# A change to a kernel

A Trainium2 kernel in raw Bass. Each change is traced through the code before it is run; then its result is given, and at the end why.

## The inputs

From the reference program:

~~~python
kernel_name = 'mk_seq_postln_d1_jaxref_r8_9eb48a'
~~~

The reference program's inputs, by name, type and shape:

~~~text
L0_attn_hidden_states: float32 [16, 256, 256]
L0_attn_qkv_w: float32 [6144, 256]
L0_attn_out_w: float32 [256, 2048]
L0_attn_gate_w: float32 [2048, 256]
L0_attn_norm_w: float32 [2048]
L0_ffn_gate_w: float32 [256, 64]
L0_ffn_bias: float32 [64]
L0_ffn_w_gate: float32 [64, 256, 96]
L0_ffn_w_up: float32 [64, 256, 96]
L0_ffn_w_down: float32 [64, 96, 256]
L0_ffn_ws_gate: float32 [256, 96]
L0_ffn_ws_up: float32 [256, 96]
L0_ffn_ws_down: float32 [96, 256]
~~~

## The kernel

This version passes the check below. Parts that the changes do not touch are left out, as marked.

~~~python
import concourse.bass as bass
from concourse import mybir
from contextlib import ExitStack
F32 = mybir.dt.float32
F16 = mybir.dt.float16
U32 = mybir.dt.uint32
ALU = mybir.AluOpType
ACT = mybir.ActivationFunctionType
P = 128
SEQS, T, HID = 16, 256, 256
TOK = SEQS * T
HEADS, HD = 32, 64
INNER = HEADS * HD
QH = 4
NQ = HEADS // QH
STEPS = SEQS * NQ
NT = T // P
# ... lines 18 to 20 left out
W_SCALE = 1024.0
EPS = 1e-5
EXP, TOPK, GROUPS, TOPG, FF = 64, 6, 8, 4, 96
CAP = 2 * ((2 * 128) * TOPK // EXP)
ROUTE_SCALE = 2.5
PAIRS = EXP // 2
ROW = HID + EXP
BANDS = 112
BAND = 64
NEG = -1e30
REGIONS = 2
FAR = 16384.0
# ... lines 33 to 36 left out
PAIR_W = 2 * 2 * NC * FF + 2 * HID
FIN = 2
FINALS = TOK // P // FIN
FACT = 4
UNIT_EARLY = 3
# ... lines 42 to 48 stand in the diff
def split_ranges(quad):
    n = PARTS if quad < EARLY else 2
    return [(i * (PARTS * PART // n), (i + 1) * (PARTS * PART // n)) for i in range(n)]
def parts_split(quad, part):
    before = sum(len(split_ranges(i)) + 1 for i in range(quad))
    return before + part * len(split_ranges(quad)) // PARTS + 1
def wait(eng, sem, value):
    if not (isinstance(value, int) and value <= 0):
        eng.wait_ge(sem, value)
def wait_apart(eng, passed, *waits):
    for sem, v in waits:
        wait(eng, sem, v)
    eng.sem_inc(passed, 1)
class Chain:
    def __init__(self, eng, sem, before, passed=None):
        self.eng, self.sem, self.before, self.n, self.passed = eng, sem, before, 0, passed
# ... lines 65 to 70 stand in the diff
            wait_apart(self.eng, self.passed, (self.sem, self.before + self.n))
def block_kernel(nc, x, xT, wprep, normw, decay, eye, tri, w_router, bias2, w_shared, w_shared_down,
                 w_experts, w_down, slot_consts, dummy_rows, out):
    grows = nc.dram_tensor("gather_rows", (TOK, ROW), F32, kind="Internal").ap()
    sums = nc.dram_tensor("sums", (REGIONS * TOK + 3 * P, HID), F32, kind="Internal").ap()
# ... lines 76 to 80 left out
    ids_t = nc.dram_tensor("slot_ids", (PAIRS, 2, CAP), F32, kind="Internal").ap()
    rows_t = grows.rearrange("(b t p) n -> b p t n", t=NT, p=P)
    out_t = out.rearrange("(c p k) n -> c p k n", p=P, k=FIN)
    with ExitStack() as ctx:
        def sb(name, shape, dt=F32):
            return ctx.enter_context(nc.sbuf_tensor(f"sb_{name}", shape, dt))
        def sem(name):
            return ctx.enter_context(nc.semaphore(name))
# ... lines 89 to 97 left out
        xn = sb("xn", [P, NT, HID])
# ... lines 99 to 108 left out
        S = sb("S", [P, QH, T + P])
        Sh = sb("Sh", [P, QH, T + P], F16)
        Sl = sb("Sl", [P, QH, T + P], F16)
        y32 = sb("y32", [P, 2 * T])
# ... lines 113 to 120 stand in the diff
        mhalf = sb("mhalf", [P, FIN])
        st6 = sb("st6", [P, 2, FIN, 6])
# ... lines 123 to 128 stand in the diff
        xr = sb("xr", [P, NT, ROW])
        in_xr = xr[:, :, :].rearrange("p t n -> p (t n)")
        wsh = in_xr[:, 0:NC * 2 * FF].rearrange("p (c n) -> p c n", c=NC)
# ... lines 132 to 134 left out
        wr = sb("wr", [P, NC, EXP])
        wshh = sb("wshh", [P, NC, 2 * FF], F16)
        wshl = sb("wshl", [P, NC, 2 * FF], F16)
        wsd = sb("wsd", [FF, HID])
        b2 = sb("b2", [P, NT, EXP])
        ident = sb("ident", [P, P])
        triu = sb("triu", [P, T], F16)
        ones = sb("ones", [P, 1])
        th = sb("th", [P, NT, EXP])
        sc = sb("sc", [P, NT, EXP])
        scb = sb("scb", [P, NT, EXP])
        top = sb("top", [P, NT * GROUPS, 8])
        gs = sb("gs", [P, NT, 2 * GROUPS])
        g8 = sb("g8", [P, NT, 8])
        grep = sb("grep", [P, NT, 2 * GROUPS])
        uns = sb("uns", [P, NT, GROUPS])
        masked = sb("masked", [P, NT, EXP])
        t8 = sb("t8", [P, NT, 8])
# ... lines 153 to 155 left out
        wsum = sb("wsum", [P, NT])
        wrec = sb("wrec", [P, NT])
        cumb = sb("cumb", [EXP, T + CAP])
        carry = sb("carry", [EXP, 1])
        vals = sb("vals", [EXP, CAP])
        found = sb("found", [EXP, CAP], U32)
        foundf = sb("foundf", [EXP, CAP])
        pen = sb("pen", [EXP, CAP])
        cand = sb("cand", [EXP, CAP])
        ids = sb("ids", [EXP, BAND])
# ... lines 166 to 169 left out
        first = sb("first", [EXP, 1])
# ... lines 171 to 210 left out
        pA, pB, pC, pO = [ctx.enter_context(nc.psum_tensor(n, [P, 512], F32)) for n in ("pA", "pB", "pC", "pO")]
        pS = ctx.enter_context(nc.psum_tensor("pS", [P, QH, 512], F32))
        pT, pH, pHT, pDn = [pA, pS[:, 0, :]], [pB, pS[:, 1, :]], [pC, pC], [pS[:, 2, :], pS[:, 3, :]]
        pGU, pUD = [pA, pS[:, 0, :]], [pS[:, 2, :], pS[:, 3, :]]
        s_dve_passed, s_pool_passed = sem("s_dve_passed"), sem("s_pool_passed")
# ... lines 216 to 222 left out
        s_decay = [sem(f"s_decay{i}") for i in range(2)]
# ... lines 224 to 231 left out
        s_S = sem("s_S")
        s_Sm = sem("s_Sm")
        s_Sh, s_Sl = sem("s_Sh"), sem("s_Sl")
        s_vh, s_vl = sem("s_vh"), sem("s_vl")
        s_C = sem("s_C")
# ... lines 237 to 243 stand in the diff
        s_ln1 = sem("s_ln1")
        s_z = sem("s_z")
# ... lines 246 to 252 stand in the diff
        s_x1h, s_x1l = sem("s_x1h"), sem("s_x1l")
        s_x1s = sem("s_x1s")
        s_x1r = sem("s_x1r")
        s_un = [sem(f"s_un{i}") for i in range(2)]
# ... lines 257 to 263 stand in the diff
        s_ids, s_idp, s_idx = sem("s_ids"), sem("s_idp"), sem("s_idx")
        s_slots = sem("s_slots")
        s_ring = [sem(f"s_ring{i}") for i in range(RING)]
# ... lines 267 to 282 left out
        HALVES = [(0, T), (T, T + P)]
        UP_AT = {2 + 6 * i: UNITS_AHEAD + i for i in range(SEQS - UNITS_AHEAD)}
        DOWN_AT = {p + 2: j for p, j in UP_AT.items()}
        def has(g):
            return not isinstance(g, int) or 0 <= g < STEPS
# ... lines 288 to 295 left out
        def behind(b):
            return not (isinstance(b, int) and b == 0)
        @block.sync
        def _(sp):
# ... lines 300 to 303 left out
            def load_decays(Q):
                wait(sp, s_decay[Q % 2], 16 * (Q // 2))
                sp.dma_start(D[:, Q, :], decay[Q]).then_inc(s_decay[Q % 2], 16)
# ... lines 307 to 327 left out
            sp.dma_start(sums[UNITS_AHEAD * T:TOK, :].rearrange("(p r) m -> p r m", p=P),
                         zeros[:, :].unsqueeze(1).broadcast_to([P, (TOK - UNITS_AHEAD * T) // P, HID])).then_inc(s_zero, 16)
# ... lines 330 to 389 left out
        def _(pe):
            def group(dst, terms, **kw):
                for i, (a, m) in enumerate(terms):
                    last = nc.tensor.matmul(dst, a, m, start=(i == 0), stop=(i == len(terms) - 1), **kw)
                return last
# ... lines 395 to 406 left out
            def weights_split(b, q, part):
                if isinstance(b, int) and b == 0:
                    pe.wait_ge(s_wl, parts_split(q, part))
            def project_q(b, q, g):
# ... lines 411 to 413 left out
                wait(pe, s_ve, g)
                transposed(b, q, pA, lambda c: c * 256).then_inc(s_q, 1)
            def project_k(b, q, g):
                weights_split(b, q, 1)
                wait(pe, s_ge, g)
# ... lines 419 to 431 left out
            def scores(q, h):
                pe.wait_ge(s_ql, h + 1)
                pe.wait_ge(s_kl, h + 1)
                wait(pe, s_Sm, 2 * h)
                i = q % 2
                products = [(kh[i], qh[i]), (kl[i], qh[i]), (kh[i], ql[i])]
                for u in range(2):
# ... lines 439 to 443 left out
                    last.then_inc(s_S, 1)
            def attention(q, h):
                pe.wait_ge(s_Sl, h + 1)
                pe.wait_ge(s_vl, h + 1)
                wait(pe, s_sq, h)
                wait(pe, s_y, h)
# ... lines 450 to 460 left out
            def output(b, q, h):
# ... lines 462 to 464 left out
                for u in range(2):
                    for t in range(NT):
                        for n, (w, y) in enumerate(PASSES):
                            last = nc.tensor.matmul(
                                pO[:, t * HID:(t + 1) * HID], (yh, yl)[y][:, u * T + t * P:u * T + (t + 1) * P],
                                Wo[:, w, q, u * HID:(u + 1) * HID], start=(q == 0 and u == 0 and t == 0 and n == 0),
                                stop=(q == NQ - 1 and u == 1 and n == 2), skip_group_check=True)
                last.then_inc(s_D, 1)
            def bank_free(attended):
                wait(pe, s_sq, attended)
                wait(pe, s_y, attended)
            def sum_squares(b, attended):
# ... lines 477 to 483 stand in the diff
                pe.wait_ge(s_x1, b)
                for t in range(NT):
                    for c in range(NC):
                        last = nc.tensor.transpose(pC[:, c * T + t * P:c * T + (t + 1) * P],
                                                   xr[:, t, c * P:(c + 1) * P], ident[:, :])
                last.then_inc(s_T, 1)
            def router(b):
                pe.wait_ge(s_x1T, b)
                for t in range(NT):
                    last = group(pC[:, t * EXP:(t + 1) * EXP],
                                 [(x1T[:, c, t * P:(t + 1) * P], wr[:, c, :]) for c in range(NC)])
                last.then_inc(s_r, 1)
            def count(b, attended):
                bank_free(attended)
                pe.wait_ge(s_mask, b)
                nc.tensor.matmul(pC[0:EXP, 0:T], mask[:, 0, :], triu[:, 0:T], start=True, stop=False)
                nc.tensor.matmul(pC[0:EXP, P:T], mask[:, 1, :], triu[:, 0:P], start=False, stop=True).then_inc(s_cum, 1)
            def unit_gate_up(j):
# ... lines 502 to 504 left out
                if j == 1:
                    pe.wait_ge(s_Sm, 2 * STEPS)
# ... lines 507 to 510 left out
                if j < UNITS_AHEAD:
                    wait(pe, s_uact, j - 1)
# ... lines 513 to 521 left out
            def unit_down(j):
                pe.wait_ge(s_ush, j + 1)
                if j < UNITS_AHEAD:
                    wait(pe, s_uev, j - 1)
# ... lines 526 to 537 left out
            def step(b, q):
                g = b * NQ + q
                tail = isinstance(b, int) and b == SEQS
                if tail and q >= 2:
# ... lines 542 to 549 left out
                    if q == 5:
                        pe.wait_ge(s_th, b)
# ... lines 552 to 653 left out
        def _(act):
            def split_weights(Q, parts=range(PARTS + 1)):
                i = Q % 2
                if Q > 0 and 0 in parts:
                    act.wait_ge(s_stage[i], 16 * (Q // 2 + 1))
                for n, (a, z_) in enumerate(split_ranges(Q)):
                    if n not in parts:
                        continue
                    if Q == 0:
                        act.wait_ge(s_part[n], 16)
                    nc.scalar.activation(Wv[:, 0, Q, a:z_], stage[:, i, a:z_], ACT.Copy, scale=W_SCALE).then_inc(s_wh, 1)
                if PARTS not in parts:
                    return
                if Q == 0:
                    act.wait_ge(s_stage[i], 16)
                    act.wait_ge(s_nw, 1)
                for u in range(2):
                    a = QW + GW + u * HID
                    last = nc.scalar.activation(Wo[:, 0, Q, u * HID:(u + 1) * HID], stage[:, i, a:a + HID],
                                                ACT.Copy, scale=nw[:, 2 * Q + u:2 * Q + u + 1])
                last.then_inc(s_wh, 1)
            def act_q(q, g):
                act.wait_ge(s_q, g + 1)
                wait(act, s_ql, g)
                wait(act, s_S, 2 * (g - 1))
                bank = pA[:, :].rearrange("p (u n) -> p u n", u=2)
                nc.scalar.activation(q32[:, :, :], bank, ACT.Silu, scale=1 / W_SCALE)
                nc.scalar.activation(qh[q % 2][:, :, :], bank, ACT.Silu, scale=1 / W_SCALE).then_inc(s_qe, 1)
            def act_k(q, g):
                act.wait_ge(s_k, g + 1)
                wait(act, s_kl, g)
                bank = pB[:, :].rearrange("p (u n) -> p u n", u=2)
                nc.scalar.activation(k32[:, :, :], bank, ACT.Silu, scale=1 / W_SCALE)
                nc.scalar.activation(kh[q % 2][:, :, :], bank, ACT.Silu, scale=1 / W_SCALE).then_inc(s_ke, 1)
            def act_v(q, g):
                act.wait_ge(s_v, g + 1)
                wait(act, s_vl, g)
                nc.scalar.activation(v32[:, :, :].rearrange("p t n -> p (t n)"), pA[:, :], ACT.Silu,
                                     scale=1 / W_SCALE).then_inc(s_ve, 1)
            def high_v(q, g):
                act.wait_ge(s_ve, g + 1)
                wait(act, s_C, g - 1)
                nc.scalar.activation(vh[q % 2][:, :, :], v32[:, :, :], ACT.Copy).then_inc(s_vh, 1)
            def high_S(h, i):
                act.wait_ge(s_Sm, 2 * h + i + 1)
                wait(act, s_C, h)
                a, z_ = HALVES[i]
                nc.scalar.activation(Sh[:, :, a:z_], S[:, :, a:z_], ACT.Copy).then_inc(s_Sh, 1)
            def act_gate(q, g):
                act.wait_ge(s_g, g + 1)
                wait(act, s_y, g - 1)
# ... lines 705 to 711 stand in the diff
                wait(act, s_D, h)
                nc.scalar.activation(yh[:, :], y32[:, :], ACT.Copy).then_inc(s_yh, 1)
            def unit_inner(j):
                act.wait_ge(s_ugu, j + 1)
                wait(act, s_udn, j - 1)
                bank = pGU[j % 2] if j < UNITS_AHEAD else pO
                nc.scalar.activation(us[0:FF, j % 2, :], bank[0:FF, 0:T], ACT.Silu, scale=1 / W_SCALE)
                nc.scalar.activation(uu[0:FF, j % 2, :], bank[0:FF, T:2 * T], ACT.Copy, scale=1 / W_SCALE).then_inc(s_uact, 1)
            def unit_store(j):
                act.wait_ge(s_udn, j + 1)
                wait(act, s_ust[j % UEV], 16 * (j // UEV))
                nc.scalar.activation(ue[j % UEV], pUD[j % 2][:, :], ACT.Copy).then_inc(s_uev, 1)
                act.wait_ge(s_uev, j + 1)
                act.dma_start(shared_t[j], ue[j % UEV].rearrange("p (t n) -> p t n", t=NT)).then_inc(s_ust[j % UEV], 16)
            def unit_keep(j):
                act.wait_ge(s_udn, j + 1)
                nc.scalar.activation(late_sh[j - UNITS_AHEAD], pO[:, :].rearrange("p (k n) -> p k n", k=FIN),
# ... lines 729 to 734 stand in the diff
                nc.scalar.activation(x1T[:, :, :].rearrange("p c n -> p (c n)"), pC[:, :], ACT.Copy)
                nc.scalar.activation(x1hl[:, 0, :, :].rearrange("p c n -> p (c n)"), pC[:, :], ACT.Copy).then_inc(s_x1T, 1)
            def evacuate_router(b):
                act.wait_ge(s_r, b)
                nc.scalar.activation(th[:, :, :].rearrange("p t n -> p (t n)"), pC[:, 0:NT * EXP], ACT.Tanh,
                                     scale=0.5).then_inc(s_th, 1)
            def step(b, q):
                g = b * NQ + q
                tail = isinstance(b, int) and b == SEQS
                early = isinstance(b, int) and b == 0 and q + 1 < EARLY
                if isinstance(b, int) and b == 0 and EARLY <= q + 1 < NQ:
                    split_weights(q + 1)
                if has(g):
# ... lines 748 to 765 stand in the diff
                if has(g):
# ... lines 767 to 776 stand in the diff
                if tail and q == 4:
                    evacuate_x1(b)
# ... lines 779 to 784 stand in the diff
            act.wait_ge(s_xin, 16)
            nc.scalar.activation(xh[:, 0:NC * T], xs[:, :], ACT.Copy).then_inc(s_xh, 1)
            split_weights(0)
            sequences(act, step)
            for u in TAIL[NQ].split():
                unit(u)
            def evacuate(p):
                act.wait_ge(s_mT, p + 1)
                wait(act, s_mgu, p - 1)
                bank = pT[p % 2][:, :].rearrange("p (c n) -> p c n", c=4)
                nc.scalar.activation(xgT[:, p % 2, :, :], bank[:, 0:NC, 0:BANDS], ACT.Copy).then_inc(s_xgT, 1)
            def inner(p):
                act.wait_ge(s_mgu, p + 1)
                wait(act, s_mh, p - 1)
                nc.scalar.activation(mhs[:, p % 2, :], pH[p % 2][0:BANDS, 0:FF], ACT.Silu).then_inc(s_mhs, 1)
            def evacuate_inner(p):
                act.wait_ge(s_mht, p + 1)
                wait(act, s_md, p - 1)
                nc.scalar.activation(mhT[:, p % 2, :], pHT[p % 2][0:FF, 0:BANDS + CAP], ACT.Copy).then_inc(s_mhT, 1)
# ... lines 804 to 815 left out
            for c in range(FINALS):
                act.wait_ge(s_nm, c + 1)
                for k in range(FIN):
                    last = nc.scalar.activation(fin[c][:, 1, k, :], fin[c][:, 0, k, :], ACT.Identity,
                                                scale=frs[:, c % FACT, k:k + 1], bias=nmr[:, c % FACT, k:k + 1])
# ... lines 821 to 824 left out
        def _(dve):
            def split_weights(Q, parts=range(PARTS + 1)):
                i = Q % 2
                for n, (a, z_) in enumerate(split_ranges(Q)):
                    if n not in parts:
                        continue
                    dve.wait_ge(s_wh, parts_split(Q, 0) + n)
                    nc.vector.scalar_tensor_tensor(Wv[:, 1, Q, a:z_], stage[:, i, a:z_], W_SCALE, Wv[:, 0, Q, a:z_],
                                                   ALU.mult, ALU.subtract).then_inc(s_wl, 1)
                if PARTS not in parts:
                    return
                dve.wait_ge(s_wh, parts_split(Q, PARTS))
                for u in range(2):
                    a = QW + GW + u * HID
                    cols = slice(u * HID, (u + 1) * HID)
                    last = nc.vector.scalar_tensor_tensor(Wo[:, 1, Q, cols], stage[:, i, a:a + HID],
                                                          nw[:, 2 * Q + u:2 * Q + u + 1], Wo[:, 0, Q, cols],
                                                          ALU.mult, ALU.subtract)
                last.then_inc(s_wl, 1)
            def gate(q, h):
                dve.wait_ge(s_C, h + 1)
                dve.wait_ge(s_ge, h + 1)
                wait(dve, s_yl, h)
                nc.vector.scalar_tensor_tensor(y32[:, :], gt[q % 2][:, :], 1.0, pC[:, :], ALU.add, ALU.mult).then_inc(s_y, 1)
            def low_y(h):
                dve.wait_ge(s_yh, h + 1)
                nc.vector.tensor_tensor(yl[:, :], y32[:, :], yh[:, :], ALU.subtract).then_inc(s_yl, 1)
            def low_q(q, g):
                dve.wait_ge(s_qe, g + 1)
                nc.vector.tensor_tensor(ql[q % 2][:, :, :], q32[:, :, :], qh[q % 2][:, :, :], ALU.subtract).then_inc(s_ql, 1)
# ... lines 855 to 868 stand in the diff
            def low_v(q, g):
                dve.wait_ge(s_vh, g + 1)
                wait(dve, s_C, g - 1)
                nc.vector.tensor_tensor(vl[q % 2][:, :, :], v32[:, :, :], vh[q % 2][:, :, :], ALU.subtract).then_inc(s_vl, 1)
            def norm_sums(b):
                f = (2 * W_SCALE) ** 2
                dve.wait_ge(s_ss, b)
                nc.vector.tensor_scalar(ssv[:, :], pC[:, 0:NT], f / INNER, f * EPS, ALU.mult, ALU.add).then_inc(s_sse, 1)
            def residual(b):
# ... lines 878 to 880 left out
                for t in range(NT):
                    last = nc.vector.scalar_tensor_tensor(z[:, t, :], pO[:, t * HID:(t + 1) * HID], rstd1[:, t:t + 1], xn[:, t, :], ALU.mult, ALU.add)
                last.then_inc(s_z, 1)
            def statistics(b):
                chain = Chain(dve, s_ln1, LN1_LINKS * (b - 1), s_dve_passed)
                dve.wait_ge(s_z, b + 1)
# ... lines 887 to 975 stand in the diff
                    dve.wait_ge(s_const, 16 * 8)
# ... lines 977 to 1029 stand in the diff
                    nc.vector.scalar_tensor_tensor(wshl[:, :, :], wsh, W_SCALE, wshh[:, :, :], ALU.mult,
                                                   ALU.subtract).then_inc(s_wshl, 1)
                if isinstance(b, int) and b == SEQS and q == 3:
                    for a in (wo, mh):
# ... lines 1034 to 1042 stand in the diff
            dve.wait_ge(s_nwin, 16)
# ... lines 1044 to 1052 stand in the diff
            last.then_inc(s_ids, 1)
            dve.wait_ge(s_idp, 1)
            nc.vector.tensor_copy(gidx[:, :], pC[0:BANDS, 0:PAIRS])
            nc.vector.tensor_copy(slotf[:, :], pO[0:BANDS, 0:PAIRS]).then_inc(s_idx, 1)
            def find_doubles():
                dve.wait_ge(s_idx, 1)
                dve.wait_ge(s_idb, 16)
                mine = slotf[BAND:BANDS, :].unsqueeze(2).broadcast_to([CAP, PAIRS, CAP])
                nc.vector.tensor_tensor(same[BAND:BANDS, :, :], same[BAND:BANDS, :, :], mine, ALU.is_equal).then_inc(s_same, 1)
                dve.wait_ge(s_same, 1)
                nc.vector.tensor_reduce(twice[BAND:BANDS, :], same[BAND:BANDS, :, :], mybir.AxisListType.X, ALU.add).then_inc(s_twice, 1)
# ... lines 1064 to 1068 left out
            def evacuate(p):
# ... lines 1070 to 1072 left out
                nc.vector.tensor_copy(wo[:, p % OUTBUF, :], pDn[p % 2][0:BANDS, 0:HID]).then_inc(s_wo, 1)
            for p in range(PAIRS + 2):
                if p < PAIRS:
                    dve.wait_ge(s_mhs, p + 1)
                    wait(dve, s_mht, p - 1)
# ... lines 1078 to 1088 left out
            for c in range(FINALS + 2):
                if c < FINALS:
# ... lines 1091 to 1093 left out
                    nc.vector.tensor_tensor(fin[c][:, 0, :, :], fin[c][:, 0, :, :], fin[c][:, 1, :, :], ALU.add).then_inc(s_fadd, 1)
# ... lines 1095 to 1102 left out
                if c >= 2:
                    i = (c - 2) % FACT
                    dve.wait_ge(s_frs, c - 1)
                    nc.vector.scalar_tensor_tensor(nmr[:, i, :], fmv[:, i, :, 0], -1.0, frs[:, i, :],
                                                   ALU.mult, ALU.mult).then_inc(s_nm, 1)
                if 1 <= c <= FINALS:
                    dve.wait_ge(s_fag, c)
                    nc.vector.tensor_scalar(vv[:, :], fmv[:, (c - 1) % FACT, :, 1], EPS, None, ALU.add).then_inc(s_fv, 1)
# ... lines 1111 to 1116 left out
        def _(pool):
            def split_tokens(b):
                at = (b % 2) * (NC * T)
                waits = [(s_xin, 16 * (b + 1))]
                if not (isinstance(b, int) and b < 2):
                    waits.append((s_g, NQ * (b - 1)))
                wait_apart(pool, s_pool_passed, *waits)
                nc.gpsimd.tensor_copy(xh[:, bass.ds(at, NC * T)], xs[:, :]).then_inc(s_xh, 1)
# ... lines 1125 to 1139 stand in the diff
            def step(b, q):
                g = b * NQ + q
                last_b = isinstance(b, int) and b == SEQS
                if behind(b) and q == 2:
                    pool.wait_ge(s_sse, b)
                    nc.gpsimd.tensor_tensor(rstd1[:, :], ssv[:, :], mhalf[:, 0:NT], ALU.pow).then_inc(s_rstd1, 1)
                    if last_b:
                        unit_product(3)
                if behind(b) and q == 3:
                    pool.wait_ge(s_var, b)
                    nc.gpsimd.tensor_tensor(rstd2[:, 0:NT], vv[:, 0:NT], mhalf[:, 0:NT], ALU.pow).then_inc(s_rstd2, 1)
                if has(g - 2):
                    add_squares(b, (q - 2) % NQ, g - 2)
                if last_b and q == 0:
                    unit_product(0)
                    unit_product(1)
                if last_b and q == 1:
                    unit_product(2)
# ... lines 1158 to 1164 stand in the diff
            sequences(pool, step)
            def gather(p):
                r = p % XRING
                wait(pool, s_mh, p + 1 - XRING)
                nc.gpsimd.indirect_dma_start(xg[:, r, :], None, grows[:, :],
                                             bass.IndirectOffsetOnAxis(ap=gidx[:, p:p + 1], axis=0)).then_inc(s_gath[r], 16)
            def scatter(p):
                pool.wait_ge(s_wo, p + 1)
                wait(pool, s_sc[p % 2], 16 * (p // 2))
                nc.gpsimd.indirect_dma_start(sums[:, :], bass.IndirectOffsetOnAxis(ap=sidx[:, p:p + 1], axis=0),
                                             wo[:, p % OUTBUF, :], None, compute_op=ALU.add).then_inc(s_sc[p % 2], 16)
            pool.wait_ge(s_idx, 1)
            pool.wait_ge(s_rows, 16 * (SEQS + 1))
# ... lines 1178 to 1181 left out
            pool.wait_ge(s_x1r, 16 * (SEQS + 1))
# ... lines 1183 to 1188 left out
            for c in range(FINALS + 2):
                if UNITS_AHEAD <= c < FINALS:
                    pool.wait_ge(s_fl[c], 16)
                    pool.wait_ge(s_uev, SEQS)
                    nc.gpsimd.tensor_tensor(fin[c][:, 1, :, :], fin[c][:, 1, :, :], late_sh[c - UNITS_AHEAD], ALU.add).then_inc(s_fp, 1)
# ... lines 1194 to 1245 left out
~~~

## The check

Each version is built for the chip and then run in the instruction-level simulator with its race detector on. The run must end, and the outputs must be finite and agree with the reference within bounds. A version can fail by a data race, a semaphore race, a deadlock, NaN or inf, wrong values, a read of memory that it has not written, or a refusal by the build. The simulator fills memory that was never written with NaN and refuses most reads of bytes that still belong to an earlier tile. The race detector takes semaphore waits and drains, with what follows from them, as order. Queue order serves between TensorE's matmuls and transposes, except in the row-tile case below; on another engine it does not order a compute instruction's write after an earlier compute instruction's read, whatever the distance. It also counts as data races, when nothing orders them, two engines on one PSUM bank and 32-partition quadrant, reads included; two matmuls from different row tiles of one tiling mode into one bank and quadrant; and two Pool instructions in which different Q7 cores both read or both write the same 16 partitions, the cores being counted from each operand's start partition. A wait on an engine's compute instruction covers its earlier compute instructions. Most reads of SBUF or PSUM bytes last written under another tensor's name are refused, padding included.

## Change 1, to the kernel above

~~~diff
--- before.py
+++ after.py
@@ -42,7 +42,7 @@
 UEV = 4
 UNITS_AHEAD = 12
 FIRST_PAIRS = 12
-LN1_LINKS, ROUTE_LINKS, FIND_LINKS = 2, 14, 5
+LN1_LINKS, ROUTE_LINKS, FIND_LINKS = 2, 13, 5
 PARTS = 4
 PART = NC * 256
 EARLY = 3
@@ -65,6 +65,7 @@
     def link(self, instruction):
         self.n += 1
         instruction.then_inc(self.sem, 1)
+    def ready(self):
         if self.passed is None:
             self.eng.wait_ge(self.sem, self.before + self.n)
         else:
@@ -113,8 +114,7 @@
         yh = sb("yh", [P, 2 * T], F16)
         yl = sb("yl", [P, 2 * T], F16)
         sq = sb("sq", [P, 2 * T])
-        fold = sb("fold", [P, T])
-        acc = sb("acc", [P, T])
+        acc = sb("acc", [P, 2 * T])
         z = sb("z", [P, NT, HID])
         ssv = sb("ssv", [P, NT])
         rstd1 = sb("rstd1", [P, NT])
@@ -123,6 +123,7 @@
         mv = sb("mv", [P, FIN, 2])
         vv = sb("vv", [P, FIN])
         rstd2 = sb("rstd2", [P, FIN])
+        nm1 = sb("nm1", [P, NT])
         nmr = sb("nmr", [P, FACT, FIN])
         frs = sb("frs", [P, FACT, FIN])
         fmv = sb("fmv", [P, FACT, FIN, 2])
@@ -237,7 +238,7 @@
         s_y = sem("s_y")
         s_yh, s_yl = sem("s_yh"), sem("s_yl")
         s_sq = sem("s_sq")
-        s_fold, s_acc = sem("s_fold"), sem("s_acc")
+        s_acc = sem("s_acc")
         s_D = sem("s_D")
         s_ss, s_sse = sem("s_ss"), sem("s_sse")
         s_rstd1 = sem("s_rstd1")
@@ -246,7 +247,8 @@
         s_var, s_rstd2 = sem("s_var"), sem("s_rstd2")
         s_x1 = sem("s_x1")
         s_T, s_x1T = sem("s_T"), sem("s_x1T")
-        s_r, s_th = sem("s_r"), sem("s_th")
+        s_r, s_th, s_sc01 = sem("s_r"), sem("s_th"), sem("s_sc01")
+        s_nm1 = sem("s_nm1")
         s_route = sem("s_route")
         s_mask, s_w = sem("s_mask"), sem("s_w")
         s_wshh, s_wshl = sem("s_wshh"), sem("s_wshl")
@@ -257,7 +259,7 @@
         s_ugu, s_uact, s_ush = sem("s_ugu"), sem("s_uact"), sem("s_ush")
         s_udn, s_uev = sem("s_udn"), sem("s_uev")
         s_ust = [sem(f"s_ust{i}") for i in range(UEV)]
-        s_cum, s_cume = sem("s_cum"), sem("s_cume")
+        s_cum, s_cume, s_car = sem("s_cum"), sem("s_cume"), sem("s_car")
         s_find = sem("s_find")
         s_rows = sem("s_rows")
         s_zero = sem("s_zero")
@@ -477,7 +479,7 @@
                 bank_free(attended)
                 pe.wait_ge(s_acc, 8 * b)
                 for t in range(NT):
-                    last = group(pC[:, t:t + 1], [(acc[:, t * P:(t + 1) * P], ones[:, 0:1])])
+                    last = group(pC[:, t:t + 1], [(acc[:, u * T + t * P:u * T + (t + 1) * P], ones[:, 0:1]) for u in range(2)])
                 last.then_inc(s_ss, 1)
             def transpose_rows(b, attended):
                 bank_free(attended)
@@ -705,7 +707,7 @@
                 nc.scalar.activation(gt[q % 2][:, :], pB[:, :], ACT.Tanh, scale=0.5 / W_SCALE).then_inc(s_ge, 1)
             def squares(h):
                 act.wait_ge(s_y, h + 1)
-                wait(act, s_fold, h)
+                wait(act, s_acc, h)
                 nc.scalar.activation(sq[:, :], pC[:, :], ACT.Square).then_inc(s_sq, 1)
             def high_y(h):
                 act.wait_ge(s_y, h + 1)
@@ -729,6 +731,23 @@
                                      ACT.Copy).then_inc(s_uev, 1)
             def unit(u):
                 (unit_inner if u[0] == "g" else unit_store)(int(u[1:]))
+            def normed(b):
+                act.wait_ge(s_nm1, b)
+                act.wait_ge(s_rows, 16 * b)
+                act.wait_ge(s_x1r, 16 * b)
+                for t in range(NT):
+                    last = nc.scalar.activation(xr[:, t, 0:HID], z[:, t, :], ACT.Identity, scale=rstd2[:, t:t + 1], bias=nm1[:, t:t + 1])
+                last.then_inc(s_x1, 1)
+            def route_scores(b):
+                act.wait_ge(s_th, b)
+                nc.scalar.activation(sc[:, :, :], th[:, :, :], ACT.Copy, scale=0.5, bias=0.5).then_inc(s_sc01, 1)
+            def running_counts(b):
+                act.wait_ge(s_cum, b)
+                act.wait_ge(s_car, b)
+                nc.scalar.activation(cumb[:, 0:T], pC[0:EXP, 0:T], ACT.Identity, bias=carry[:, 0:1]).then_inc(s_cume, 1)
+            def carry_counts(b):
+                act.wait_ge(s_cume, b)
+                nc.scalar.activation(carry[:, :], cumb[:, T - 1:T], ACT.Copy).then_inc(s_car, 1)
             def evacuate_x1(b):
                 act.wait_ge(s_T, b)
                 act.wait_ge(s_x1s, 16 * b)
@@ -748,18 +767,26 @@
                     act_q(q, g)
                 if early:
                     split_weights(q + 1, (0, 1))
-                if behind(b) and q == 4 and not tail:
-                    evacuate_router(b)
+                if behind(b) and not tail:
+                    if q == 4:
+                        evacuate_router(b)
+                    if q == 6:
+                        running_counts(b)
+                    if q == 7:
+                        carry_counts(b)
+                if has(g - 1):
+                    high_v((q - 1) % NQ, g - 1)
                 if has(g):
                     act_k(q, g)
                 if early:
                     split_weights(q + 1, (2,))
+                if behind(b) and q == 3:
+                    normed(b)
                 if has(g - 1):
                     high_S(g - 1, 0)
+                    high_S(g - 1, 1)
                 if has(g):
                     act_v(q, g)
-                if has(g - 1):
-                    high_S(g - 1, 1)
                 if has(g - 2):
                     squares(g - 2)
                     high_y(g - 2)
@@ -767,10 +794,11 @@
                     if early:
                         split_weights(q + 1, (3, PARTS))
                     act_gate(q, g)
-                if behind(b) and q == 3 and not tail:
-                    evacuate_x1(b)
-                if has(g):
-                    high_v(q, g)
+                if behind(b) and not tail:
+                    if q == 3:
+                        evacuate_x1(b)
+                    if q == 4:
+                        route_scores(b)
                 if isinstance(b, int) and b == 0 and q == NQ - 1:
                     act.wait_ge(s_const, 16 * 8)
                     nc.scalar.activation(wshh[:, :, :], wsh, ACT.Copy, scale=W_SCALE).then_inc(s_wshh, 1)
@@ -779,6 +807,9 @@
                     for u in BETWEEN.split():
                         unit(u)
                     evacuate_router(b)
+                    route_scores(b)
+                if tail and q == 5:
+                    running_counts(b)
                 if tail:
                     for u in TAIL[q].split():
                         unit(u)
@@ -855,14 +886,15 @@
             def low_k(q, g):
                 dve.wait_ge(s_ke, g + 1)
                 nc.vector.tensor_tensor(kl[q % 2][:, :, :], k32[:, :, :], kh[q % 2][:, :, :], ALU.subtract).then_inc(s_kl, 1)
-            def decayed(b, q, h):
-                dve.wait_ge(s_S, 2 * h + 2)
-                if isinstance(b, int) and b == 0:
-                    dve.wait_ge(s_decay[q % 2], 16 * (q // 2 + 1))
+            def decayed(b, q, h, part):
+                if part == 0:
+                    dve.wait_ge(s_S, 2 * h + 2)
+                    if isinstance(b, int) and b == 0:
+                        dve.wait_ge(s_decay[q % 2], 16 * (q // 2 + 1))
+                    wait(dve, s_Sl, h)
                 d = D[:, q, :].rearrange("p (h n) -> p h n", h=QH)
-                wait(dve, s_Sl, h)
-                nc.vector.tensor_tensor(S[:, :, 0:T], pS[:, :, 0:T], d, ALU.mult).then_inc(s_Sm, 1)
-                nc.vector.tensor_tensor(S[:, :, T:T + P], pS[:, :, T:T + P], d[:, :, 0:P], ALU.mult).then_inc(s_Sm, 1)
+                a, z_ = HALVES[part]
+                nc.vector.tensor_tensor(S[:, :, a:z_], pS[:, :, a:z_], d[:, :, 0:z_ - a], ALU.mult).then_inc(s_Sm, 1)
             def low_S(h):
                 dve.wait_ge(s_Sh, 2 * h + 2)
                 nc.vector.tensor_tensor(Sl[:, :, :], S[:, :, :], Sh[:, :, :], ALU.subtract).then_inc(s_Sl, 1)
@@ -887,89 +919,113 @@
                 for t in range(NT):
                     last = nc.vector.bn_stats(st6[:, 0, t, :], z[:, t, :])
                 chain.link(last)
+                chain.ready()
                 for t in range(NT):
                     last = nc.vector.bn_aggr(mv[:, t, :], st6[:, 0, t, :])
                 chain.link(last)
+                chain.ready()
                 nc.vector.tensor_scalar(vv[:, 0:NT], mv[:, 0:NT, 1], EPS, None, ALU.add).then_inc(s_var, 1)
                 assert chain.n == LN1_LINKS
-            def normed(b):
+            def shift(b):
                 dve.wait_ge(s_rstd2, b)
-                dve.wait_ge(s_rows, 16 * b)
-                dve.wait_ge(s_x1r, 16 * b)
-                for t in range(NT):
-                    last = nc.vector.tensor_scalar(xr[:, t, 0:HID], z[:, t, :], mv[:, t, 0:1], rstd2[:, t:t + 1],
-                                                   ALU.subtract, ALU.mult)
-                last.then_inc(s_x1, 1)
+                nc.vector.scalar_tensor_tensor(nm1[:, :], mv[:, 0:NT, 0], -1.0, rstd2[:, 0:NT], ALU.mult, ALU.mult).then_inc(s_nm1, 1)
             route = {}
-            def route_scores(b):
-                chain = route["chain"] = Chain(dve, s_route, ROUTE_LINKS * (b - 1), s_dve_passed)
+            def route_biased(b):
+                route["chain"] = Chain(dve, s_route, ROUTE_LINKS * (b - 1), s_dve_passed)
                 dve.wait_ge(s_th, b)
-                chain.link(nc.vector.tensor_scalar(sc[:, :, :], th[:, :, :], 0.5, 0.5, ALU.mult, ALU.add))
-                chain.link(nc.vector.tensor_tensor(scb[:, :, :], sc[:, :, :], b2[:, :, :], ALU.add))
+                route["chain"].link(nc.vector.scalar_tensor_tensor(scb[:, :, :], th[:, :, :], 0.5, b2[:, :, :], ALU.mult, ALU.add))
+            def route_best(b):
+                route["chain"].ready()
                 by_group = scb[:, :, :].rearrange("p t (g e) -> p (t g) e", g=GROUPS)
                 for k in range(NT * GROUPS):
                     last = nc.vector.max(top[:, k, :], by_group[:, k, :])
-                chain.link(last)
+                route["chain"].link(last)
+            def route_group_scores(b):
+                route["chain"].ready()
                 best = top[:, :, :].rearrange("p (t g) e -> p t g e", t=NT)
-                chain.link(nc.vector.tensor_tensor(gs[:, :, 0:GROUPS], best[:, :, :, 0], best[:, :, :, 1], ALU.add))
-            def route_groups(b):
-                chain = route["chain"]
+                route["chain"].link(nc.vector.tensor_tensor(gs[:, :, 0:GROUPS], best[:, :, :, 0], best[:, :, :, 1], ALU.add))
+            def route_top_groups(b):
+                route["chain"].ready()
                 for t in range(NT):
                     last = nc.vector.max(g8[:, t, :], gs[:, t, :])
-                chain.link(last)
-                chain.link(nc.vector.memset(g8[:, :, TOPG:8], NEG))
+                route["chain"].link(last)
+            def route_four(b):
+                route["chain"].ready()
+                route["chain"].link(nc.vector.memset(g8[:, :, TOPG:8], NEG))
+            def route_replace_groups(b):
+                route["chain"].ready()
                 for t in range(NT):
                     last = nc.vector.match_replace(grep[:, t, :], g8[:, t, :], gs[:, t, :], NEG)
-                chain.link(last)
-                chain.link(nc.vector.tensor_tensor(uns[:, :, :], grep[:, :, 0:GROUPS], gs[:, :, 0:GROUPS], ALU.is_equal))
-            def route_experts(b):
-                chain = route["chain"]
+                route["chain"].link(last)
+            def route_dropped(b):
+                route["chain"].ready()
+                route["chain"].link(nc.vector.tensor_tensor(uns[:, :, :], grep[:, :, 0:GROUPS], gs[:, :, 0:GROUPS], ALU.is_equal))
+            def route_masked(b):
+                route["chain"].ready()
                 out3 = [a[:, :, :].rearrange("p t (g e) -> p (t g) e", g=GROUPS) for a in (masked, scb)]
                 dropped = uns[:, :, :].rearrange("p t g -> p (t g)").unsqueeze(2).broadcast_to([P, NT * GROUPS, EXP // GROUPS])
-                chain.link(nc.vector.scalar_tensor_tensor(out3[0], dropped, NEG, out3[1], ALU.mult, ALU.add))
+                route["chain"].link(nc.vector.scalar_tensor_tensor(out3[0], dropped, NEG, out3[1], ALU.mult, ALU.add))
+            def route_top_experts(b):
+                route["chain"].ready()
                 for t in range(NT):
                     last = nc.vector.max(t8[:, t, :], masked[:, t, :])
-                chain.link(last)
-                chain.link(nc.vector.memset(t8[:, :, TOPK:8], NEG))
+                route["chain"].link(last)
+            def route_six(b):
+                route["chain"].ready()
+                route["chain"].link(nc.vector.memset(t8[:, :, TOPK:8], NEG))
+            def route_replace_experts(b):
+                route["chain"].ready()
                 for t in range(NT):
                     last = nc.vector.match_replace(mrep[:, t, :], t8[:, t, :], masked[:, t, :], NEG)
-                chain.link(last)
+                route["chain"].link(last)
+            def route_mask(b):
+                route["chain"].ready()
                 nc.vector.tensor_tensor(mask[:, :, :], mrep[:, :, :], masked[:, :, :], ALU.not_equal).then_inc(s_mask, 1)
-            def route_weights(b):
-                chain = route["chain"]
+            def weigh_selected(b):
                 dve.wait_ge(s_mask, b)
+                dve.wait_ge(s_sc01, b)
                 for t in range(NT):
                     last = nc.vector.scalar_tensor_tensor(wsel[:, t, :], mask[:, t, :], 1.0, sc[:, t, :], ALU.mult, ALU.mult,
                                                           accum_out=wsum[:, t:t + 1])
-                chain.link(last)
-                chain.link(nc.vector.reciprocal(wrec[:, :], wsum[:, :]))
+                route["chain"].link(last)
+            def weigh_reciprocal(b):
+                route["chain"].ready()
+                route["chain"].link(nc.vector.reciprocal(wrec[:, :], wsum[:, :]))
+            def weigh_rows(b):
+                route["chain"].ready()
                 for t in range(NT):
                     last = nc.vector.tensor_scalar(xr[:, t, HID:ROW], wsel[:, t, :], wrec[:, t:t + 1], ROUTE_SCALE,
                                                    ALU.mult, ALU.mult)
                 last.then_inc(s_w, 1)
-                assert chain.n == ROUTE_LINKS, chain.n
+                assert route["chain"].n == ROUTE_LINKS, route["chain"].n
             def unit_product(j):
                 dve.wait_ge(s_uact, j + 1)
                 nc.vector.tensor_tensor(us[0:FF, j % 2, :], us[0:FF, j % 2, :], uu[0:FF, j % 2, :], ALU.mult).then_inc(s_ush, 1)
             def low_x1(b):
                 dve.wait_ge(s_x1T, b)
                 nc.vector.tensor_tensor(x1hl[:, 1, :, :], x1T[:, :, :], x1hl[:, 0, :, :], ALU.subtract).then_inc(s_x1l, 1)
-            def running_counts(b):
-                dve.wait_ge(s_cum, b)
-                nc.vector.tensor_scalar(cumb[:, 0:T], pC[0:EXP, 0:T], carry[:, 0:1], None, ALU.add).then_inc(s_cume, 1)
-            def search(b):
-                wait_apart(dve, s_dve_passed, (s_cume, b))
-                for k in range(0, CAP, 8):
-                    nc.vector.max_index(found[:, k:k + 8], vals[:, k:k + 8], cumb[:, :])
-            def fill_slots(b):
-                chain = Chain(dve, s_find, FIND_LINKS * (b - 1), s_dve_passed)
-                chain.link(nc.vector.tensor_copy(carry[:, :], cumb[:, T - 1:T]))
-                chain.link(nc.vector.tensor_copy(foundf[:, :], found[:, :]))
-                chain.link(nc.vector.tensor_scalar(pen[:, :], foundf[:, :], float(T), FAR, ALU.is_ge, ALU.mult))
-                chain.link(nc.vector.scalar_tensor_tensor(cand[:, :], foundf[:, :], first[:, 0:1], pen[:, :], ALU.add, ALU.add))
+            def search(b, part):
+                if part == 0:
+                    wait_apart(dve, s_dve_passed, (s_cume, b))
+                for k in range(part * (CAP // 3), (part + 1) * (CAP // 3), 8):
+                    last = nc.vector.max_index(found[:, k:k + 8], vals[:, k:k + 8], cumb[:, :])
+                if part == 2:
+                    route["slots"] = Chain(dve, s_find, FIND_LINKS * (b - 1), s_dve_passed)
+                    route["slots"].link(last)
+            def slots_found(b):
+                route["slots"].ready()
+                route["slots"].link(nc.vector.tensor_copy(foundf[:, :], found[:, :]))
+            def slots_missing(b):
+                route["slots"].ready()
+                route["slots"].link(nc.vector.tensor_scalar(pen[:, :], foundf[:, :], float(T), FAR, ALU.is_ge, ALU.mult))
+            def slots_tokens(b):
+                route["slots"].ready()
+                route["slots"].link(nc.vector.scalar_tensor_tensor(cand[:, :], foundf[:, :], first[:, 0:1], pen[:, :], ALU.add, ALU.add))
+            def slots_filled(b):
+                route["slots"].ready()
                 nc.vector.tensor_tensor(ids[:, 0:CAP], ids[:, 0:CAP], cand[:, :], ALU.min)
-                chain.link(nc.vector.tensor_scalar(first[:, :], first[:, :], float(T), None, ALU.add))
-                assert chain.n == FIND_LINKS, chain.n
+                route["slots"].link(nc.vector.tensor_scalar(first[:, :], first[:, :], float(T), None, ALU.add))
+                assert route["slots"].n == FIND_LINKS, route["slots"].n
             def step(b, q):
                 g = b * NQ + q
                 if isinstance(b, int) and b == 0 and q == NQ - 1:
@@ -977,53 +1033,89 @@
                     nc.vector.tensor_copy(triu[:, :], triu32).then_inc(s_tri, 1)
                     dve.wait_ge(s_mhalf, 2)
                     nc.vector.tensor_copy(cumb[:, T:T + CAP], vals[:, :])
+                    nc.vector.tensor_scalar(b2[:, :, :], b2[:, :, :], 0.5, None, ALU.add)
+                early = isinstance(b, int) and b == 0 and q + 1 < EARLY
+                if isinstance(b, int) and b == 0 and EARLY <= q + 1 < NQ:
+                    split_weights(q + 1)
                 if behind(b):
                     if q == 2:
                         norm_sums(b)
                     if q == 3:
                         residual(b)
+                        statistics(b)
                     if q == 4:
                         low_x1(b)
                     if q == 5:
-                        route_groups(b)
+                        route_four(b)
+                if has(g - 1):
+                    decayed(b, (q - 1) % NQ, g - 1, 0)
+                if behind(b):
+                    if q == 3:
+                        shift(b)
+                    if q == 5:
+                        route_replace_groups(b)
                     if q == 6:
-                        running_counts(b)
-                early = isinstance(b, int) and b == 0 and q + 1 < EARLY
-                if isinstance(b, int) and b == 0 and EARLY <= q + 1 < NQ:
-                    split_weights(q + 1)
+                        weigh_selected(b)
+                    if q == 7:
+                        search(b, 1)
+                if has(g - 1):
+                    decayed(b, (q - 1) % NQ, g - 1, 1)
+                if behind(b):
+                    if q == 5:
+                        route_dropped(b)
+                    if q == 7:
+                        search(b, 2)
                 if has(g - 1):
                     low_v((q - 1) % NQ, g - 1)
-                    decayed(b, (q - 1) % NQ, g - 1)
                 if behind(b):
-                    if q == 3:
-                        statistics(b)
                     if q == 4:
-                        route_scores(b)
+                        route_biased(b)
                     if q == 5:
-                        route_experts(b)
+                        route_masked(b)
+                    if q == 6:
+                        weigh_reciprocal(b)
+                    if q == 7:
+                        slots_found(b)
                 if has(g - 2):
                     gate((q - 2) % NQ, g - 2)
+                if behind(b):
+                    if q == 5:
+                        route_top_experts(b)
+                    if q == 7:
+                        slots_missing(b)
                 if has(g):
                     low_q(q, g)
                 if early:
                     split_weights(q + 1, (0, 1))
-                if behind(b) and q == 3:
-                    normed(b)
+                if behind(b) and q == 5:
+                    route_six(b)
+                    route_replace_experts(b)
+                    route_mask(b)
+                if behind(b) and q == 7:
+                    slots_tokens(b)
                 if has(g):
                     low_k(q, g)
                 if early:
                     split_weights(q + 1, (2,))
-                if behind(b) and q == 6:
-                    search(b)
+                if behind(b):
+                    if q == 4:
+                        route_best(b)
+                        route_group_scores(b)
+                    if q == 6:
+                        weigh_rows(b)
+                    if q == 7:
+                        slots_filled(b)
                 if has(g - 1):
                     low_S(g - 1)
+                if behind(b):
+                    if q == 4:
+                        route_top_groups(b)
+                    if q == 6:
+                        search(b, 0)
                 if has(g - 2):
                     low_y(g - 2)
                 if early:
                     split_weights(q + 1, (3, PARTS))
-                if behind(b) and q == 7:
-                    fill_slots(b)
-                    route_weights(b)
                 if isinstance(b, int) and b == 0 and q == NQ - 1:
                     dve.wait_ge(s_decay[q % 2], 16 * (q // 2 + 1))
                     dve.wait_ge(s_wshh, 1)
@@ -1034,9 +1126,9 @@
                         nc.vector.memset(a, 0.0)
             nc.vector.memset(zeros[:, :], 0.0).then_inc(s_init, 1)
             nc.vector.memset(z[:, :, :], 0.0).then_inc(s_z, 1)
-            for a, value in ((ones[:, :], 1.0), (gs[:, :, :], NEG), (carry[:, :], 0.0), (first[:, :], 0.0),
-                             (ids[:, :], 4 * FAR)):
+            for a, value in ((ones[:, :], 1.0), (gs[:, :, :], NEG), (first[:, :], 0.0), (ids[:, :], 4 * FAR)):
                 nc.vector.memset(a, value)
+            nc.vector.memset(carry[:, :], 0.0).then_inc(s_car, 1)
             dve.wait_ge(s_xh, 1)
             nc.vector.tensor_tensor(xl[:, 0:NC * T], xs[:, :], xh[:, 0:NC * T], ALU.subtract).then_inc(s_x, 1)
             split_weights(0, range(PARTS))
@@ -1044,9 +1136,11 @@
             nc.vector.tensor_scalar(nw[:, :], nw[:, :], W_SCALE, None, ALU.mult).then_inc(s_nw, 1)
             split_weights(0, (PARTS,))
             sequences(dve, step)
+            route["slots"].ready()
             chain = Chain(dve, s_slots, 0)
             nc.vector.scalar_tensor_tensor(idss[:, :], ids[:, :], region, dummy, ALU.add, ALU.min)
             chain.link(nc.vector.tensor_scalar(idsg[:, :], ids[:, :], float(TOK - 1), None, ALU.min))
+            chain.ready()
             for dst, src in ((bandg, idsg), (bands, idss)):
                 for e, (a, z_) in enumerate(((0, BAND), (BAND, BANDS))):
                     last = nc.vector.tensor_scalar(dst[:, a:z_], src[:, 0:z_ - a], pick[:, e:e + 1], None, ALU.mult)
@@ -1125,15 +1219,13 @@
                 pool.wait_ge(s_xh, b + 1)
                 nc.gpsimd.tensor_tensor(xl[:, bass.ds(at, NC * T)], xs[:, :], xh[:, bass.ds(at, NC * T)], ALU.subtract).then_inc(s_x, 1)
             def add_squares(b, q, h):
-                pool.wait_ge(s_sq, h + 1)
-                wait(pool, s_acc, h)
-                nc.gpsimd.tensor_tensor(fold[:, :], sq[:, 0:T], sq[:, T:2 * T], ALU.add).then_inc(s_fold, 1)
                 if q == 0:
-                    wait_apart(pool, s_pool_passed, (s_fold, h + 1), (s_ss, b))
-                    nc.gpsimd.tensor_copy(acc[:, :], fold[:, :]).then_inc(s_acc, 1)
+                    wait_apart(pool, s_pool_passed, (s_sq, h + 1), (s_ss, b))
+                    nc.gpsimd.tensor_copy(acc[:, :], sq[:, :]).then_inc(s_acc, 1)
                 else:
-                    pool.wait_ge(s_fold, h + 1)
-                    nc.gpsimd.tensor_tensor(acc[:, :], acc[:, :], fold[:, :], ALU.add).then_inc(s_acc, 1)
+                    pool.wait_ge(s_sq, h + 1)
+                    wait(pool, s_acc, h)
+                    nc.gpsimd.tensor_tensor(acc[:, :], acc[:, :], sq[:, :], ALU.add).then_inc(s_acc, 1)
             def unit_product(j):
                 pool.wait_ge(s_uact, j + 1)
                 nc.gpsimd.tensor_tensor(us[0:FF, j % 2, :], us[0:FF, j % 2, :], uu[0:FF, j % 2, :], ALU.mult).then_inc(s_ush, 1)
@@ -1158,7 +1250,7 @@
                 if last_b and q == 3:
                     for j in range(4, UNITS_AHEAD):
                         unit_product(j)
-                if q == 5 and not last_b:
+                if q == 4 and not last_b:
                     split_tokens(b + 1)
             nc.gpsimd.memset(mhalf[:, :], -0.5).then_inc(s_mhalf, 1)
             nc.gpsimd.iota(vals[:, :], [[1, CAP]], base=1, channel_multiplier=0, allow_small_or_imprecise_dtypes=True).then_inc(s_mhalf, 1)
~~~

### Trace

1. Diff in order:
 - ROUTE_LINKS goes from 14 to 13. `Chain.link` only increments, and `ready` waits.
 - `fold` goes, `acc` becomes [P, 2T], `nm1` is new. `s_fold` goes; `s_sc01`, `s_nm1`, `s_car` come.
 - PE `sum_squares` sums two halves into pC. ACT `squares` waits on `s_acc`.
 - `normed`, the `sc` write, `running_counts` and the carry copy move to ACT. `high_v` and `high_S` move within the ACT step.
 - DVE splits `decayed`, cuts routing, weights and search into pieces, and folds 0.5 into `b2`.
 - Pool accumulates `sq` directly; `split_tokens` moves from q=5 to q=4.

2. Do the link counts agree?
 - Route: biased 1, best 2, group_scores 3, top_groups 4, four 5, replace_groups 6, dropped 7, masked 8, top_experts 9, six 10, replace_experts 11, weigh_selected 12, reciprocal 13. That equals 13.
 - Find: search part 2, found, missing, tokens, filled, giving 5.
 - The last `route["slots"].ready()` waits for 5*15+5 = 80, the true total.
 - Each dependent piece begins with `ready()`, except `weigh_selected`, which waits for `s_mask` and `s_sc01`. `route_mask` is reached through its own `ready` and then `s_mask`. Both constants close.

3. Does `search` cover every slot? CAP = 2*(256*6//64) = 48, so CAP//3 = 16. Parts write k = 0,8; 16,24; 32,40. Part 2's increment covers the earlier two. `found` is rewritten at b+1, q=6, long after the `ready` calls that follow its read. Closed.

4. Squares.
 - `sq` column u*T + t*P is read from `acc` with the same index; both halves sum into pC[:, t], with start on u=0. The result is the old sum.
 - Pool at h=8b waits for `s_sq` and for `s_ss` b. The latter follows PE's read of `acc` after `s_acc` 8b. Other h wait for `s_acc` h.
 - Could this hang, since `squares(8b+1)` now needs `s_acc` 8b+1, hence `s_ss` b? It would if `sum_squares` had to wait for `s_sq` 8b+2. But DVE `norm_sums(b)` waits for `s_ss` b at the head of q=2, before `gate(8b)` in that step, and the passing code has the same order. So `attended` cannot exceed 8b, and `squares(8b-1)` needs only `s_acc` 8b-1. No cycle.

5. `normed` on ACT.
 - It waits for `s_nm1` b, `s_rows` and `s_x1r`. `shift` waited for `s_rstd2` b, so Pool's `rstd2` and DVE's `z` are ordered through DVE.
 - The formula rstd*z - mean*rstd equals the old one.
 - Next write of `z`: DVE has since passed `s_x1T` b, which follows PE's `s_x1` wait. `weigh_rows` loses its direct `s_rows` wait, but the same `s_x1T` path carries it.
 - Can ACT sit in `normed` while PE needs it? It stands after `act_k(3)`, while PE's transposes need a free pC after attention(8b+1). That requires `squares(8b+1)`, later in the ACT step. So projections q and k precede the transposes in PE, and `normed` needs nothing later. `shift` itself waits only for Pool's q=3 pow, whose `s_var` comes from `statistics`, now ahead of it.

6. In the tail, Pool does `unit_product(3)` at q=2, before the pow of q=3; it waits for `s_uact` 4. ACT now blocks in `normed` ahead of `TAIL[3]`. That is safe only if unit 3's inner work is in TAIL[0..2]. The string is left out. Pool's schedule (0, 1 at q=0; 2 at q=1; 3 at q=2) suits that, but nothing printed settles it.

7. `count` waits for `s_mask`, now after `gate(g-2)` and `low_q(g)` at q=5. Old `running_counts` stood at the head of q=6, after `gate(8b+3)` of q=5, so `count` follows attention(8b+3) and its `bank_free`. That needs `squares(8b+3)`, which follows `act_q(5)` on ACT, so `project_q(5)` precedes `count`. No cycle.

8. `running_counts` reads pC on ACT. The bank's next writer is attention(8b+4), whose printed waits name `s_Sl` 8b+5, increments of DVE step 5. These did not cover the old DVE read at step 6 either, so ordering must rest on a wait in the left-out PE lines, where `s_cume` keeps its name and count. In the tail ACT does this at q=5 before `TAIL[5]`; PE's order there is left out.

9. Carry. DVE's memset gives `s_car` 1. `running_counts(1)` needs 1; `carry_counts(1)` waits for `s_cume` 1 and makes 2, which `running_counts(2)` needs. At the tail, 16 is needed and 1+15 exist. The copy reads `cumb` before the next overwrite through the same wait. `search(b)` ends at q=7, and ACT meets later DVE increments before q=6 of b+1. Each threshold has one set of increments that can meet it.

10. Scores. `scb` = 0.5*th + (b2+0.5), one rounding apart from before. `b2` is changed once, at b=0 q=7, after `s_const` 128, and DVE waits on its own later increments before b=1 q=4. `sc` is written by ACT after `s_th`; `weigh_selected` waits for `s_sc01`. The next `th` write on ACT comes after DVE increments that follow that wait. `sc`'s next write likewise.

11. Reordering of `high_v` and `high_S`. `high_v(g-1)` waits for `s_ve` g, and `act_v(g)` waits for `s_vl` g, so `v32` is safe. `high_S` part 1 before `act_v(g)` needs `decayed` part 1, behind only `shift`, `weigh_selected` (`s_sc01` from q=4), `search` part 1 (ready inputs) and `route_replace_groups`. Besides ACT's own later `high_v(g)`, PE's `project_q(g+1)` alone waits for `s_ve` g+1 in print, so no ring forms.

12. `split_tokens(b+1)` at q=4 waits for `s_xin` 16(b+2) and `s_g` 8b, satisfied by step 8b. Operands: ACT reads SBUF and PSUM, Pool touches SBUF only, and `Copy` takes an immediate 0.5. The Trainium skill's page "ScalarE: Activation LUTs" states that scale and bias may be immediates or per-partition pointers and that cheap functions such as copy and identity sit in every set. Space: `fold` out, half of `acc` in, plus 8 bytes of `nm1` before padding.

13. Weighing: no printed line gives a race or a miscount. The riskiest access is ACT's write of `xr` in `normed`, closed by `s_nm1`, `s_rows` and `s_x1r`. The remaining doubt is a tail hang over the unseen TAIL order. The forecast is a pass.

Verdict before the run: it passes the check (chance of passing: 77 in 100).

### Result

The version passed the check. It also gave the right result on a Trainium2 chip.

## Why change 1 passed

A near version failed with a data race:

~~~text
RaceCondition: Single-core race (core 0)
READ(sb_ids) without proper synchronization with prior op WRITE(sb_ids) which is DVE instruction #1988, but this READ is only synchronized with DVE instructions through #1987.
Prior Instruction I-5178 : DVE TensorTensor out=[dt.float32@sb_ids_set:[[64, 64], [1, 48]]] in=[dt.float32@sb_ids_set:[[64, 64], [1, 48]], dt.float32@sb_cand_set:[[48, 64], [1, 48]]] op=AluOpType.min 
[cut]
~~~

From that version to this one:

~~~diff
--- before.py
+++ after.py
@@ -1137,4 +1137,5 @@
             split_weights(0, (PARTS,))
             sequences(dve, step)
+            route["slots"].ready()
             chain = Chain(dve, s_slots, 0)
             nc.vector.scalar_tensor_tensor(idss[:, :], ids[:, :], region, dummy, ALU.add, ALU.min)
~~~

The change takes the wait out of `Chain.link` and puts it in `ready`. `slots_filled` writes `ids` with an `ALU.min` instruction that has no increment, then links the `first` update and does not wait. Formerly `fill_slots` linked that update, and `link` itself waited on `s_find`.

Within the sequences the next block's `ready` calls order the following `ids` access. After the sequences, `idss` and `idsg` read `ids`, and the added `route["slots"].ready()` is the line that orders them. It waits for `s_find` at 5*15 + 5 = 80. The increment to 80 belongs to the instruction after the min, and by the stated check a wait on an engine's compute instruction covers its earlier compute instructions.

The near version differs only in lacking that line. Its message names the DVE TensorTensor min on `sb_ids` as #1988, with the read synchronized only through #1987, likely the `cand` instruction whose increment the `ready` in `slots_filled` awaited. The reader is likely the `idss` instruction.

That this same-engine read after write lacks synchronization is in the message; for the chip, the VectorE page reports stale reads with no semaphore between the two ops, and also says one intervening DVE op removed the staleness. Here the `first` update intervenes, so chip harm in the near version is unclear and not run.

The trace in hindsight. Step 2 decided it: its recount of 13 and 5 links and of the final wait at 80 is right. It checked the last `ready` as a count only, and never named the `ids` read that this line protects; step 13 put the riskiest access in `normed` instead.

Step 11 is false in "behind only": `norm_sums`, `residual`, `statistics`, `low_x1` and `route_four` also stand ahead of `decayed` part 1 in their steps.

Steps 5, 6, 7 and 8 rested in part on left-out lines: PE's step order, the `TAIL` strings and PE's wait on `s_cume`. The pass settles the doubts of a tail hang and of the pC order for the simulator; the correct chip run shows no hang there.

To carry over. When a chain's wait is split from its increment, look past the last link to every reader after the loop, and check that a wait reaches the writes that carry no increment of their own, as `ids` does here.
